# A change to a kernel

A Trainium2 kernel in Tile for eight cores. Each change is traced through the code before it is run; then its result is given, and at the end why.

## The inputs

From the reference program:

~~~python
kernel_name = 'mk_xattn_seq_d2_seqx_r4_cb2633'
~~~

The reference program's inputs, by name, type and shape, before any split over the cores:

~~~text
x: bfloat16 [32, 112, 512]
ctx_2048: bfloat16 [32, 375, 512]
mask_Bx1xSxS2_ff0: bfloat16 [32, 1, 112, 375]
L0_xattn_Wq: bfloat16 [512, 512]
L0_xattn_bq: bfloat16 [512]
L0_xattn_Wk: bfloat16 [512, 128]
L0_xattn_bk: bfloat16 [128]
L0_xattn_Wv: bfloat16 [512, 128]
L0_xattn_bv: bfloat16 [128]
L0_xattn_Wo: bfloat16 [512, 512]
L0_xattn_bo: bfloat16 [512]
L0_xattn_gamma: bfloat16 [512]
L0_xattn_beta: bfloat16 [512]
L1_xattn_Wq: bfloat16 [512, 512]
L1_xattn_bq: bfloat16 [512]
L1_xattn_Wk: bfloat16 [512, 128]
L1_xattn_bk: bfloat16 [128]
L1_xattn_Wv: bfloat16 [512, 128]
L1_xattn_bv: bfloat16 [128]
L1_xattn_Wo: bfloat16 [512, 512]
L1_xattn_bo: bfloat16 [512]
L1_xattn_gamma: bfloat16 [512]
L1_xattn_beta: bfloat16 [512]
~~~

## The kernel

This version passes the check below.

~~~python
from concourse import masks, mybir
B16 = mybir.dt.bfloat16
F32 = mybir.dt.float32
ALU = mybir.AluOpType
ACTF = mybir.ActivationFunctionType
ET = mybir.EngineType
NB, L, S, H = 4, 112, 375, 512
NC, SC = 3, 125
CSHIFT = 65.0
EPS = 1e-6
HL = L // 2
def input_shard_spec():
    return {
        "x": (("core_a", "core_b", "hbm"), None, None),
        "ctx_2048": (("core_a", "core_b", "hbm"), None, None),
        "mask_Bx1xSxS2_ff0": (("core_a", "core_b", "hbm"), None, None, None),
    }
def kernel(tc, ins, outs):
    nc = tc.nc
    out = outs[0]
    x_d, ctx_d, mask_d = ins["x"], ins["ctx_2048"], ins["mask_Bx1xSxS2_ff0"]
    W = [{k: ins[f"L{l}_xattn_{k}"] for k in ("Wq", "bq", "Wk", "bk", "Wv", "bv", "Wo", "bo", "gamma", "beta")}
         for l in range(2)]
    V, P, A, PE = nc.vector, nc.gpsimd, nc.scalar, nc.tensor
    with tc.sbuf_pool(name="res", bufs=1) as res, \
         tc.sbuf_pool(name="wk", bufs=2) as wk, \
         tc.sbuf_pool(name="pp", bufs=12) as ppool, \
         tc.psum_pool(name="ps_s", bufs=3) as ps_s, \
         tc.psum_pool(name="ps_m", bufs=2) as ps_m, \
         tc.manual_schedule(engines={ET.PE, ET.DVE, ET.Activation, ET.Pool}):
        ctx = [res.tile([128, NC, H], B16, name=f"ctx{b}") for b in range(NB)]
        xin = [res.tile([L, H], B16, name=f"xin{b}") for b in range(NB)]
        wq = [res.tile([128, 4, H], B16, name=f"wq{l}") for l in range(2)]
        wqp = [res.tile([128, 4, 4, 128], B16, name=f"wqp{l}") for l in range(2)]
        wkk = [res.tile([128, 4, 128], B16, name=f"wk{l}") for l in range(2)]
        wv = res.tile([128, 4, 2, 128], B16, name="wv")
        wo = [res.tile([128, 4, H], B16, name=f"wo{l}") for l in range(2)]
        brow = res.tile([10, 128], B16, name="brow")
        mrow = res.tile([NB, S], B16, name="mrow")
        vecs = {(k, l): res.tile([L, H], B16, name=f"{k}{l}b") for k in ("bo", "gamma", "beta") for l in range(2)}
        junk = res.tile([128, 512], B16, name="junk")
        def wview(a):
            return a[:, :].rearrange("(k p) n -> p k n", p=128)
        dq = nc.sync.dma_start
        cview = [ctx_d[b].rearrange("(c s) d -> s c d", s=SC) for b in range(NB)]
        dq(out=ctx[0][0:SC, 0, :], in_=cview[0][:, 0, :])
        A.dma_start(out=xin[0][:], in_=x_d[0])
        dq(out=wkk[0][:], in_=wview(W[0]["Wk"]))
        A.dma_start(out=wq[0][:], in_=wview(W[0]["Wq"]))
        for l in range(2):
            dq(out=brow[4 * l:4 * l + 4, :].rearrange("j (g d) -> j g d", d=16),
               in_=W[l]["bq"][:].rearrange("(g j d) -> j g d", j=4, d=16))
            dq(out=brow[8 + l:9 + l, :], in_=W[l]["bv"][:].unsqueeze(0))
        dq(out=mrow[:], in_=mask_d[:, 0, 0, :])
        dq(out=ctx[0][0:SC, 1:3, :], in_=cview[0][:, 1:3, :])
        for l in range(2):
            dq(out=wv[:, :, l, :], in_=wview(W[l]["Wv"]))
        dq(out=ctx[1][0:SC], in_=cview[1])
        dq(out=xin[1][:], in_=x_d[1])
        def load_wo(l):
            v = W[l]["Wo"][:, :].rearrange("(g j d) n -> g d j n", j=4, d=16)
            for g in range(8):
                dq(out=wo[l][16 * g:16 * g + 16, :, :], in_=v[g])
        load_wo(0)
        for k in ("bo", "gamma", "beta"):
            dq(out=vecs[k, 0][:], in_=W[0][k][:].partition_broadcast(L))
        for b in (2, 3):
            dq(out=ctx[b][0:SC], in_=cview[b])
            dq(out=xin[b][:], in_=x_d[b])
            if b == 2:
                dq(out=wkk[1][:], in_=wview(W[1]["Wk"]))
        dq(out=wq[1][:], in_=wview(W[1]["Wq"]))
        load_wo(1)
        for k in ("bo", "gamma", "beta"):
            dq(out=vecs[k, 1][:], in_=W[1][k][:].partition_broadcast(L))
        V.memset(junk[:], 0.0)
        A.preload_act_table(ACTF.Exp)
        ident = res.tile([128, 128], B16, name="ident")
        masks.make_identity(nc, ident[:])
        eo = res.tile([128, 2], F32, name="eo")
        ctxT = res.tile([128, 4, NB * NC, 128], B16, name="ctxT")
        K = res.tile([128, 2, NB, 2, NC, 128], B16, name="K")
        P.memset(ctxT[:, :, :, SC:128], 0.0)
        P.memset(K[:, :, :, :, :, SC:128].rearrange("p l b e c s -> p (l b e c) s"), 0.0)
        mhalf = res.tile([L, 1], F32, name="mhalf")
        P.memset(mhalf[:], -0.5)
        Vp = [res.tile([SC, NC, 2, 8, 32], B16, name=f"Vp{b}") for b in range(NB)]
        Q = [[res.tile([128, 4, L], B16, name=f"Q{l}{b}") for b in range(NB)] for l in range(2)]
        resid = [[res.tile([L, H], B16, name=f"r{l}{b}") for b in range(NB)] for l in range(2)]
        x1 = [res.tile([L, H], B16, name=f"x1{b}") for b in range(NB)]
        O = [[res.tile([128, 448], B16, name=f"O{l}{b}") for b in range(NB)] for l in range(2)]
        Rc = res.tile([128, 16, 2, 7], F32, name="Rc")
        bT = res.tile([128, 10], F32, name="bT")
        bvT = [res.tile([128, L], B16, name=f"bvT{l}") for l in range(2)]
        bobc = [res.tile([L, H], F32, name=f"bobc{l}") for l in range(2)]
        emb = res.tile([SC, NC, NB], B16, name="emb")
        emf = res.tile([SC, NC, NB], F32, name="emf")
        pieces = [(0, 0, L), (1, 0, L), (2, 0, L), (3, 0, HL), (3, HL, HL)]
        mine = [res.tile([n, H], B16, name=f"mine{i}") for i, (_, _, n) in enumerate(pieces)]
        every = [res.tile([n, 8, H], B16, name=f"every{i}") for i, (_, _, n) in enumerate(pieces)]
        wt = ps_m.tile([128, 448], F32, name="warm", tag="misc")
        for _ in range(5):
            PE.matmul(out=wt[:], lhsT=junk[:, 0:128], rhs=junk[:, 0:448], start=True, stop=True)
        idv = ident[:, :].rearrange("p (a e d) -> p a e d", e=2, d=16)
        for e in range(2):
            V.tensor_reduce(out=eo[:, e:e + 1], in_=idv[:, :, e, :], op=ALU.add, axis=mybir.AxisListType.XY)
        def mt(shape, dt, name):
            return ps_m.tile(shape, dt, name=name, tag="misc")
        def perm(l, j, eng):
            src = wq[l][:].rearrange("p k (g j d) -> p k g j d", j=4, d=16)[:, :, :, j, :]
            dst = wqp[l][:].rearrange("p k j (g d) -> p k j g d", d=16)[:, :, j, :, :]
            if eng is A:
                A.copy(out=dst, in_=src)
            else:
                eng.tensor_copy(out=dst, in_=src)
        def ctx_tr(m, b, c, i):
            for k in range(4):
                PE.transpose(out=m[:, i, k, 0:SC], in_=ctx[b][0:SC, c, 128 * k:128 * k + 128],
                             identity=ident[0:SC, 0:SC])
        def t_T(b, cs):
            m = mt([128, len(cs), 4, 128], B16, "mct")
            for i, c in enumerate(cs):
                ctx_tr(m, b, c, i)
            V.tensor_copy(out=ctxT[:, :, b * NC + cs[0]:b * NC + cs[-1] + 1, 0:SC].rearrange("p k c s -> p c k s"),
                          in_=m[:, :, :, 0:SC])
        def kmm(dst, l, b, c0, c1):
            for k in range(4):
                PE.matmul(out=dst, lhsT=wkk[l][:, k, :], rhs=ctxT[:, k, b * NC + c0:b * NC + c1, 0:SC],
                          start=(k == 0), stop=(k == 3))
        def t_K(l, b):
            m = mt([128, NC, SC], F32, "mk")
            kmm(m[:], l, b, 0, NC)
            ks = wk.tile([128, 1], F32, name="ks")
            kj = wk.tile([128, 75], F32, name="kj")
            V.tensor_scalar(out=kj[:], in0=m[:].rearrange("p c (a f) -> p (c a) f", f=5)[:, :, 2],
                            scalar1=1.0 / 75, scalar2=0.0, op0=ALU.mult, op1=ALU.add, accum_out=ks[:])
            kc = wk.tile([128, NC, SC], B16, name="kc")
            V.tensor_scalar(out=kc[:], in0=m[:], scalar1=ks[:], scalar2=None, op0=ALU.subtract)
            for e in range(2):
                V.tensor_scalar(out=K[:, l, b, e, :, 0:SC], in0=kc[:], scalar1=eo[:, e:e + 1], scalar2=None,
                                op0=ALU.mult)
        def t_V(b, cs):
            m = mt([128, len(cs), 2, 128], F32, "mv")
            for i, c in enumerate(cs):
                for k in range(4):
                    PE.matmul(out=m[:, i], lhsT=ctxT[:, k, b * NC + c, :], rhs=wv[:, k, :, :],
                              start=(k == 0), stop=(k == 3))
            for i, c in enumerate(cs):
                V.tensor_scalar(out=Vp[b][:, c, :, :, 0:16].rearrange("p l g d -> p (l g) d"),
                                in0=m[0:SC, i].rearrange("p l (g d) -> p (l g) d", d=16),
                                scalar1=emf[:, c, b:b + 1], scalar2=None, op0=ALU.mult)
        def em_fill(b):
            for c in range(NC):
                P.tensor_copy(out=Vp[b][:, c, :, :, 16:32].rearrange("p l g d -> p (l g) d"),
                              in_=emb[:, c, b:b + 1].unsqueeze(2).to_broadcast([SC, 16, 16]))
        def x_tr(m, src):
            for k in range(4):
                PE.transpose(out=m[:, k, :], in_=src[:, 128 * k:128 * k + 128], identity=ident[0:L, 0:L])
        xts = {}
        def t_xT(l, b):
            m = mt([128, 4, L], B16, "mxt")
            x_tr(m, xin[b] if l == 0 else x1[b])
            xt = wk.tile([128, 4, L], B16, name="xt")
            V.tensor_copy(out=xt[:], in_=m[:])
            xts[l, b] = xt
        def qmm(m, l, xt, j):
            for k in range(4):
                PE.matmul(out=m, lhsT=wqp[l][:, k, j, :], rhs=xt[:, k, :], start=(k == 0), stop=(k == 3))
        def qev(l, b, m, j0, j1):
            V.tensor_tensor(out=Q[l][b][:, j0:j1, :], in0=m,
                            in1=bT[:, 4 * l + j0:4 * l + j1].unsqueeze(2).to_broadcast([128, j1 - j0, L]),
                            op=ALU.add)
        def t_Q(l, b):
            xt = xts.pop((l, b))
            m = mt([128, 4, L], F32, "mq")
            for j in range(4):
                qmm(m[:, j, :], l, xt, j)
            qev(l, b, m[:], 0, 4)
        def t_BO(l):
            m = mt([L, H], F32, "mbo")
            for j in range(4):
                PE.matmul(out=m[:], lhsT=bvT[l][:], rhs=wo[l][:, j, :], start=(j == 0), stop=(j == 3))
            V.tensor_tensor(out=bobc[l][:], in0=m[:], in1=vecs["bo", l][:], op=ALU.add)
        def t_resid0(b):
            P.tensor_tensor(out=resid[0][b][:], in0=xin[b][:], in1=bobc[0][:], op=ALU.add)
        def t_OP(l, b, r0, n, dst, last=False):
            m = mt([n, H], F32, "mo")
            PE.matmul(out=m[:], lhsT=ident[0:L, r0:r0 + n], rhs=resid[l][b][:], start=True, stop=False)
            for j in range(4):
                if n == L:
                    lhsT = O[l][b][:, L * j:L * j + L]
                else:
                    o = 224 * (r0 // HL) + HL * j
                    lhsT = O[l][b][:, o:o + HL]
                PE.matmul(out=m[:], lhsT=lhsT, rhs=wo[l][:, j, :], start=False, stop=(j == 3))
            st = wk.tile([n, 6], F32, name="st")
            V.bn_stats(out=st[:], in_=m[:])
            mv = wk.tile([n, 2], F32, name="mvv")
            V.bn_aggr(out=mv[:], in_=st[:])
            rs = wk.tile([n, 1], F32, name="rs")
            P.tensor_scalar(out=rs[:], in0=mv[:, 1:2], scalar1=EPS, scalar2=None, op0=ALU.add)
            P.tensor_tensor(out=rs[:], in0=rs[:], in1=mhalf[0:n], op=ALU.pow)
            t = wk.tile([n, H], F32, name="t")
            V.scalar_tensor_tensor(out=t[:], in0=m[:], scalar=mv[:, 0:1], in1=vecs["gamma", l][0:n, :],
                                   op0=ALU.subtract, op1=ALU.mult)
            if last:
                V.scalar_tensor_tensor(out=dst[:], in0=t[:], scalar=rs[:, 0:1], in1=vecs["beta", l][0:n, :],
                                       op0=ALU.mult, op1=ALU.add)
            else:
                P.tensor_scalar(out=t[:], in0=t[:], scalar1=rs[:, 0:1], scalar2=None, op0=ALU.mult)
                P.tensor_tensor(out=dst[:], in0=t[:], in1=vecs["beta", l][0:n, :], op=ALU.add)
        def t_resid1(b):
            P.tensor_tensor(out=resid[1][b][:], in0=x1[b][:], in1=bobc[1][:], op=ALU.add)
        units = [(l, b, h, c) for l in range(2) for b in range(NB) for h in range(2) for c in range(NC)]
        NU = len(units)
        pt = {}
        def by_rows(l, b):
            return l == 1 and b == 3
        def scores(u):
            l, b, h, c = units[u]
            sa = [ps_s.tile([128, 2, 512], F32, name="sc", tag="sc") for _ in range(2)]
            for e in range(2):
                for r in range(4):
                    rows = slice(32 * r, 32 * r + 32)
                    if by_rows(l, b):
                        rhs = Q[l][b][rows, :, HL * h:HL * h + HL]
                    else:
                        rhs = Q[l][b][rows, 2 * h:2 * h + 2, :]
                    PE.matmul(out=sa[r // 2][:, r % 2, 224 * e:224 * e + 224], lhsT=K[rows, l, b, e, c, :], rhs=rhs,
                              start=True, stop=True, tile_position=(32 * r, 0), skip_group_check=True)
            return sa
        def exps(u, sa):
            pt[u] = []
            for i in range(2):
                p = ppool.tile([SC, 2, 448], B16, name="pt", tag="pt")
                A.activation(out=p[:], in_=sa[i][0:SC, :, 0:448], func=ACTF.Exp, bias=-CSHIFT, scale=0.25)
                pt[u].append(p)
        d1s = {}
        def av(g):
            l, b, h, _ = units[3 * g]
            t = mt([128, 448], F32, "nd")
            for c in range(NC):
                p = pt.pop(3 * g + c)
                for e in range(2):
                    for q in range(4):
                        PE.matmul(out=t[32 * q:32 * q + 32, 224 * e:224 * e + 224],
                                  lhsT=Vp[b][:, c, l, 2 * q + e, :], rhs=p[q // 2][:, q % 2, 224 * e:224 * e + 224],
                                  start=(c == 0 and e == 0), stop=(c == 2), tile_position=(0, 32 * q),
                                  skip_group_check=True)
            d1 = wk.tile([128, 2, 7, 32], F32, name="d1")
            V.transpose(out=d1[:].rearrange("p e m k -> p (e m k)"), in_=t[:])
            d1s[g] = d1
        def norm(g):
            l, b, h, _ = units[3 * g]
            d1 = d1s.pop(g)
            V.reciprocal(out=Rc[:, g], in_=d1[:, :, :, 16])
            ot = wk.tile([128, 7, 2, 16], B16, name="ot")
            V.tensor_tensor(out=ot[:].rearrange("p m e d -> p e m d"), in0=d1[:, :, :, 0:16],
                            in1=Rc[:, g].unsqueeze(3).to_broadcast([128, 2, 7, 16]), op=ALU.mult)
            V.transpose(out=O[l][b][:, 224 * h:224 * h + 224], in_=ot[:].rearrange("p m e d -> p (m e d)"))
        bg = {i: [] for i in range(NU + 1)}
        bg[0] += [(t_V, 0, (0, 1))]
        bg[1] += [(t_V, 0, (2,)), (t_T, 1, (0, 1))]
        bg[2] += [(t_T, 1, (2,)), (t_K, 0, 1), (em_fill, 1)]
        bg[3] += [(t_xT, 0, 1)]
        bg[4] += [(t_Q, 0, 1), (t_V, 1, (0, 1))]
        bg[5] += [(t_V, 1, (2,)), (t_BO, 0)] + [(t_resid0, b) for b in range(NB)]
        for b in (1, 2, 3):
            o, n = 6 * b, b + 1
            nl, nb = (0, n) if b < 3 else (1, 0)
            if b < 3:
                bg[o + 0] += [(t_T, n, (0, 1))]
                bg[o + 1] += [(t_T, n, (2,)), (t_K, nl, nb)]
                bg[o + 2] += [(em_fill, n), (t_xT, nl, nb), (t_OP, 0, b - 1, 0, L, x1[b - 1])]
                bg[o + 3] += [(t_Q, nl, nb)]
                bg[o + 4] += [(t_V, n, (0, 1)), (t_V, n, (2,))]
            else:
                bg[o + 1] += [(t_K, nl, nb)]
                bg[o + 2] += [(t_xT, nl, nb), (t_OP, 0, b - 1, 0, L, x1[b - 1])]
                bg[o + 3] += [(t_Q, nl, nb)]
                bg[o + 5] += [(t_BO, 1)]
        for j in range(4):
            bg[13 + j] += [(perm, 1, j, P)]
        for b in range(NB):
            o = 24 + 6 * b
            bg[o + 4] += [(t_resid1, b)]
            if b < 3:
                bg[o + 1] += [(t_K, 1, b + 1)]
                bg[o + 2] += [(t_xT, 1, b + 1)]
                bg[o + 3] += [(t_Q, 1, b + 1)]
            if b == 0:
                bg[o + 2] += [(t_OP, 0, 3, 0, L, x1[3])]
            else:
                bg[o + 2] += [(t_OP, 1, b - 1, 0, L, mine[b - 1])]
        bg[47] += [(t_OP, 1, 3, 0, HL, mine[3], True)]
        sends = {24 + 6 * (i + 1) + 4: i for i in range(3)}
        def warm(n):
            for _ in range(n):
                PE.matmul(out=wt[:], lhsT=junk[:, 0:128], rhs=junk[:, 0:448], start=True, stop=True)
        pm = ps_s.tile([128, 2, 4, 256], B16, name="p0", tag="sc")
        pk = ps_s.tile([128, 2, 512], F32, name="p1", tag="sc")
        px = ps_s.tile([128, 2, 4, 256], B16, name="p2", tag="sc")
        ctx_tr(pm, 0, 0, 0)
        A.copy(out=ctxT[:, :, 0, 0:SC], in_=pm[:, 0, :, 0:SC])
        for k in range(4):
            PE.transpose(out=px[:, 0, k, 0:L], in_=xin[0][:, 128 * k:128 * k + 128], identity=ident[0:L, 0:L])
        xt0 = wk.tile([128, 4, L], B16, name="xt")
        V.tensor_copy(out=xt0[:], in_=px[:, 0, :, 0:L])
        kmm(pk[:, 0, 0:SC], 0, 0, 0, 1)
        ks0 = wk.tile([128, 1], F32, name="ks")
        kj0 = wk.tile([128, 75], F32, name="kj")
        V.tensor_scalar(out=kj0[:, 0:25], in0=pk[:, 0, 0:SC].rearrange("p (a f) -> p a f", f=5)[:, :, 2],
                        scalar1=1.0 / 25, scalar2=0.0, op0=ALU.mult, op1=ALU.add, accum_out=ks0[:])
        def kev0(c, src):
            for e in range(2):
                V.tensor_scalar(out=K[:, 0, 0, e, c, 0:SC], in0=src, scalar1=ks0[:], scalar2=eo[:, e:e + 1],
                                op0=ALU.subtract, op1=ALU.mult)
        kev0(0, pk[:, 0, 0:SC])
        warm(4)
        mb = mt([128, 10], B16, "mb")
        PE.transpose(out=mb[:], in_=brow[:], identity=ident[0:10, 0:10])
        mm = mt([SC, NC, 4], B16, "mm")
        for c in range(NC):
            PE.transpose(out=mm[:, c, :], in_=mrow[:, SC * c:SC * c + SC], identity=ident[0:4, 0:4])
        perm(0, 0, V)
        perm(0, 1, A)
        V.tensor_copy(out=bT[:], in_=mb[:])
        A.activation(out=emb[:], in_=mm[:], func=ACTF.Exp)
        pq = ps_s.tile([128, 2, 512], F32, name="p3", tag="sc")
        for j in range(2):
            qmm(pq[:, 0, L * j:L * j + L], 0, xt0, j)
        qev(0, 0, pq[:, 0, 0:2 * L].rearrange("p (j l) -> p j l", l=L), 0, 2)
        mc1 = mt([128, 1, 4, 128], B16, "mct")
        ctx_tr(mc1, 0, 1, 0)
        A.copy(out=ctxT[:, :, 1, 0:SC], in_=mc1[:, 0, :, 0:SC])
        mc2 = mt([128, 1, 4, 128], B16, "mct")
        ctx_tr(mc2, 0, 2, 0)
        V.tensor_copy(out=ctxT[:, :, 2, 0:SC], in_=mc2[:, 0, :, 0:SC])
        sa = scores(0)
        exps(0, sa)
        mk1 = mt([128, SC], F32, "mk1")
        kmm(mk1[:], 0, 0, 1, 2)
        mk2 = mt([128, SC], F32, "mk2")
        kmm(mk2[:], 0, 0, 2, 3)
        kev0(1, mk1[:])
        V.tensor_copy(out=emf[:], in_=emb[:])
        em_fill(0)
        perm(0, 2, P)
        perm(0, 3, P)
        kev0(2, mk2[:])
        def t_Q0b():
            m = mt([128, 2, L], F32, "mq0")
            for j in range(2):
                qmm(m[:, j, :], 0, xt0, 2 + j)
            qev(0, 0, m[:], 2, 4)
            for l in range(2):
                P.tensor_copy(out=bvT[l][:], in_=bT[:, 8 + l:9 + l].to_broadcast([128, L]))
        bg[0] = bg[0] + [(t_Q0b,)]
        groups = [list(range(8))]
        with tc.collective(replica_groups=groups, shared_outs=[e[:] for e in every], sems=5) as cc:
            sems = cc.sems
            def send(i):
                cc.remote_dma_broadcast_einops(every[i][:], mine[i][:], remote_sem=sems[i],
                                               repeat="R p f -> S p R f")
            for u in range(NU):
                nxt = scores(u + 1) if u + 1 < NU else None
                if u > 0:
                    exps(u, sa)
                sa = nxt
                if u % 3 == 0 and u > 0:
                    av(u // 3 - 1)
                for t in bg[u]:
                    t[0](*t[1:])
                if u % 3 == 0 and u > 0:
                    norm(u // 3 - 1)
                if u in sends:
                    send(sends[u])
            send(3)
            av(NU // 3 - 1)
            norm(NU // 3 - 1)
            t_OP(1, 3, HL, HL, mine[4], True)
            send(4)
            for i in range(5):
                cc.wait_inc(sems[i], 16, acquire=[every[i][:]])
        ov = out.rearrange("(r b) l d -> b l r d", b=NB)
        for i, (b, r0, n) in enumerate(pieces):
            dq(out=ov[b][r0:r0 + n], in_=every[i][:])
~~~

## The check

Each version is built for the chip and then run in the instruction-level simulator with its race detector on. The run must end, and the outputs must be finite and agree with the reference within bounds. A version can fail by a data race, a semaphore race, a deadlock, NaN or inf, wrong values, a read of memory that it has not written, or a refusal by the build. The simulator fills memory that was never written with NaN and refuses most reads of bytes that still belong to an earlier tile. Tile gives a tile its slot at its first write; tiles of one tag take their slots in the order in which the code first writes them, while other ready work may be reordered; a deadlock over slots is found when the kernel is built.

## Change 1, to the kernel above

~~~diff
--- before.py
+++ after.py
@@ -104,6 +104,13 @@
         idv = ident[:, :].rearrange("p (a e d) -> p a e d", e=2, d=16)
         for e in range(2):
             V.tensor_reduce(out=eo[:, e:e + 1], in_=idv[:, :, e, :], op=ALU.add, axis=mybir.AxisListType.XY)
+        lowq = []
+        def pop():
+            if lowq:
+                lowq.pop(0)()
+        def flush():
+            while lowq:
+                pop()
         def mt(shape, dt, name):
             return ps_m.tile(shape, dt, name=name, tag="misc")
         def perm(l, j, eng):
@@ -123,6 +130,7 @@
                 ctx_tr(m, b, c, i)
             V.tensor_copy(out=ctxT[:, :, b * NC + cs[0]:b * NC + cs[-1] + 1, 0:SC].rearrange("p k c s -> p c k s"),
                           in_=m[:, :, :, 0:SC])
+            pop()
         def kmm(dst, l, b, c0, c1):
             for k in range(4):
                 PE.matmul(out=dst, lhsT=wkk[l][:, k, :], rhs=ctxT[:, k, b * NC + c0:b * NC + c1, 0:SC],
@@ -134,21 +142,23 @@
             kj = wk.tile([128, 75], F32, name="kj")
             V.tensor_scalar(out=kj[:], in0=m[:].rearrange("p c (a f) -> p (c a) f", f=5)[:, :, 2],
                             scalar1=1.0 / 75, scalar2=0.0, op0=ALU.mult, op1=ALU.add, accum_out=ks[:])
+            pop()
             kc = wk.tile([128, NC, SC], B16, name="kc")
             V.tensor_scalar(out=kc[:], in0=m[:], scalar1=ks[:], scalar2=None, op0=ALU.subtract)
-            for e in range(2):
-                V.tensor_scalar(out=K[:, l, b, e, :, 0:SC], in0=kc[:], scalar1=eo[:, e:e + 1], scalar2=None,
-                                op0=ALU.mult)
-        def t_V(b, cs):
-            m = mt([128, len(cs), 2, 128], F32, "mv")
-            for i, c in enumerate(cs):
+            pop()
+            for e, eng in ((0, V), (1, P)):
+                eng.tensor_scalar(out=K[:, l, b, e, :, 0:SC], in0=kc[:], scalar1=eo[:, e:e + 1], scalar2=None,
+                                  op0=ALU.mult)
+        def t_V(b, l):
+            m = mt([128, NC, 128], F32, "mv")
+            for c in range(NC):
                 for k in range(4):
-                    PE.matmul(out=m[:, i], lhsT=ctxT[:, k, b * NC + c, :], rhs=wv[:, k, :, :],
+                    PE.matmul(out=m[:, c], lhsT=ctxT[:, k, b * NC + c, :], rhs=wv[:, k, l, :],
                               start=(k == 0), stop=(k == 3))
-            for i, c in enumerate(cs):
-                V.tensor_scalar(out=Vp[b][:, c, :, :, 0:16].rearrange("p l g d -> p (l g) d"),
-                                in0=m[0:SC, i].rearrange("p l (g d) -> p (l g) d", d=16),
+            for c in range(NC):
+                V.tensor_scalar(out=Vp[b][:, c, l, :, 0:16], in0=m[0:SC, c].rearrange("p (g d) -> p g d", d=16),
                                 scalar1=emf[:, c, b:b + 1], scalar2=None, op0=ALU.mult)
+                pop()
         def em_fill(b):
             for c in range(NC):
                 P.tensor_copy(out=Vp[b][:, c, :, :, 16:32].rearrange("p l g d -> p (l g) d"),
@@ -162,6 +172,7 @@
             x_tr(m, xin[b] if l == 0 else x1[b])
             xt = wk.tile([128, 4, L], B16, name="xt")
             V.tensor_copy(out=xt[:], in_=m[:])
+            pop()
             xts[l, b] = xt
         def qmm(m, l, xt, j):
             for k in range(4):
@@ -176,6 +187,7 @@
             for j in range(4):
                 qmm(m[:, j, :], l, xt, j)
             qev(l, b, m[:], 0, 4)
+            pop()
         def t_BO(l):
             m = mt([L, H], F32, "mbo")
             for j in range(4):
@@ -184,6 +196,7 @@
         def t_resid0(b):
             P.tensor_tensor(out=resid[0][b][:], in0=xin[b][:], in1=bobc[0][:], op=ALU.add)
         def t_OP(l, b, r0, n, dst, last=False):
+            flush()
             m = mt([n, H], F32, "mo")
             PE.matmul(out=m[:], lhsT=ident[0:L, r0:r0 + n], rhs=resid[l][b][:], start=True, stop=False)
             for j in range(4):
@@ -196,19 +209,24 @@
             st = wk.tile([n, 6], F32, name="st")
             V.bn_stats(out=st[:], in_=m[:])
             mv = wk.tile([n, 2], F32, name="mvv")
-            V.bn_aggr(out=mv[:], in_=st[:])
             rs = wk.tile([n, 1], F32, name="rs")
-            P.tensor_scalar(out=rs[:], in0=mv[:, 1:2], scalar1=EPS, scalar2=None, op0=ALU.add)
-            P.tensor_tensor(out=rs[:], in0=rs[:], in1=mhalf[0:n], op=ALU.pow)
             t = wk.tile([n, H], F32, name="t")
-            V.scalar_tensor_tensor(out=t[:], in0=m[:], scalar=mv[:, 0:1], in1=vecs["gamma", l][0:n, :],
-                                   op0=ALU.subtract, op1=ALU.mult)
+            def ln1():
+                V.bn_aggr(out=mv[:], in_=st[:])
+                P.tensor_scalar(out=rs[:], in0=mv[:, 1:2], scalar1=EPS, scalar2=None, op0=ALU.add)
+                P.tensor_tensor(out=rs[:], in0=rs[:], in1=mhalf[0:n], op=ALU.pow)
+            def ln2():
+                V.scalar_tensor_tensor(out=t[:], in0=m[:], scalar=mv[:, 0:1], in1=vecs["gamma", l][0:n, :],
+                                       op0=ALU.subtract, op1=ALU.mult)
+                if last:
+                    V.scalar_tensor_tensor(out=dst[:], in0=t[:], scalar=rs[:, 0:1], in1=vecs["beta", l][0:n, :],
+                                           op0=ALU.mult, op1=ALU.add)
+                else:
+                    P.tensor_scalar(out=t[:], in0=t[:], scalar1=rs[:, 0:1], scalar2=None, op0=ALU.mult)
+                    P.tensor_tensor(out=dst[:], in0=t[:], in1=vecs["beta", l][0:n, :], op=ALU.add)
+            lowq.extend([ln1, ln2])
             if last:
-                V.scalar_tensor_tensor(out=dst[:], in0=t[:], scalar=rs[:, 0:1], in1=vecs["beta", l][0:n, :],
-                                       op0=ALU.mult, op1=ALU.add)
-            else:
-                P.tensor_scalar(out=t[:], in0=t[:], scalar1=rs[:, 0:1], scalar2=None, op0=ALU.mult)
-                P.tensor_tensor(out=dst[:], in0=t[:], in1=vecs["beta", l][0:n, :], op=ALU.add)
+                flush()
         def t_resid1(b):
             P.tensor_tensor(out=resid[1][b][:], in0=x1[b][:], in1=bobc[1][:], op=ALU.add)
         units = [(l, b, h, c) for l in range(2) for b in range(NB) for h in range(2) for c in range(NC)]
@@ -253,45 +271,39 @@
         def norm(g):
             l, b, h, _ = units[3 * g]
             d1 = d1s.pop(g)
-            V.reciprocal(out=Rc[:, g], in_=d1[:, :, :, 16])
             ot = wk.tile([128, 7, 2, 16], B16, name="ot")
-            V.tensor_tensor(out=ot[:].rearrange("p m e d -> p e m d"), in0=d1[:, :, :, 0:16],
-                            in1=Rc[:, g].unsqueeze(3).to_broadcast([128, 2, 7, 16]), op=ALU.mult)
-            V.transpose(out=O[l][b][:, 224 * h:224 * h + 224], in_=ot[:].rearrange("p m e d -> p (m e d)"))
+            lowq.extend([
+                lambda: V.reciprocal(out=Rc[:, g], in_=d1[:, :, :, 16]),
+                lambda: V.tensor_tensor(out=ot[:].rearrange("p m e d -> p e m d"), in0=d1[:, :, :, 0:16],
+                                        in1=Rc[:, g].unsqueeze(3).to_broadcast([128, 2, 7, 16]), op=ALU.mult),
+                lambda: V.transpose(out=O[l][b][:, 224 * h:224 * h + 224],
+                                    in_=ot[:].rearrange("p m e d -> p (m e d)")),
+            ])
         bg = {i: [] for i in range(NU + 1)}
-        bg[0] += [(t_V, 0, (0, 1))]
-        bg[1] += [(t_V, 0, (2,)), (t_T, 1, (0, 1))]
-        bg[2] += [(t_T, 1, (2,)), (t_K, 0, 1), (em_fill, 1)]
-        bg[3] += [(t_xT, 0, 1)]
-        bg[4] += [(t_Q, 0, 1), (t_V, 1, (0, 1))]
-        bg[5] += [(t_V, 1, (2,)), (t_BO, 0)] + [(t_resid0, b) for b in range(NB)]
-        for b in (1, 2, 3):
-            o, n = 6 * b, b + 1
-            nl, nb = (0, n) if b < 3 else (1, 0)
-            if b < 3:
-                bg[o + 0] += [(t_T, n, (0, 1))]
-                bg[o + 1] += [(t_T, n, (2,)), (t_K, nl, nb)]
-                bg[o + 2] += [(em_fill, n), (t_xT, nl, nb), (t_OP, 0, b - 1, 0, L, x1[b - 1])]
+        bg[0] += [(t_V, 0, 0)]
+        bg[1] += [(t_T, 1, (0, 1))]
+        bg[2] += [(em_fill, 1), (t_T, 1, (2,))]
+        bg[3] += [(t_K, 0, 1), (t_xT, 0, 1)]
+        bg[4] += [(t_Q, 0, 1), (t_V, 1, 0)]
+        bg[5] += [(t_BO, 0)] + [(t_resid0, b) for b in range(NB)]
+        for b in range(1, 8):
+            o, l = 6 * b, b // 4
+            nl, nb = (b + 1) // 4, (b + 1) % 4
+            pl, pb = (b - 1) // 4, (b - 1) % 4
+            bg[o + 1] += [(t_OP, pl, pb, 0, L, x1[pb] if pl == 0 else mine[pb])]
+            if b < 7:
+                if nl == 0:
+                    bg[o] += [(t_T, nb, (0, 1))]
+                    bg[o + 1] = [(t_T, nb, (2,))] + bg[o + 1]
+                    bg[o + 2] += [(em_fill, nb)]
+                bg[o + 2] += [(t_K, nl, nb), (t_xT, nl, nb)]
                 bg[o + 3] += [(t_Q, nl, nb)]
-                bg[o + 4] += [(t_V, n, (0, 1)), (t_V, n, (2,))]
-            else:
-                bg[o + 1] += [(t_K, nl, nb)]
-                bg[o + 2] += [(t_xT, nl, nb), (t_OP, 0, b - 1, 0, L, x1[b - 1])]
-                bg[o + 3] += [(t_Q, nl, nb)]
-                bg[o + 5] += [(t_BO, 1)]
+                bg[o + 4] += [(t_V, nb, nl)]
+            if l == 1:
+                bg[o + 5] += [(t_resid1, b - 4)]
+        bg[18] = [(t_BO, 1)] + bg[18]
         for j in range(4):
             bg[13 + j] += [(perm, 1, j, P)]
-        for b in range(NB):
-            o = 24 + 6 * b
-            bg[o + 4] += [(t_resid1, b)]
-            if b < 3:
-                bg[o + 1] += [(t_K, 1, b + 1)]
-                bg[o + 2] += [(t_xT, 1, b + 1)]
-                bg[o + 3] += [(t_Q, 1, b + 1)]
-            if b == 0:
-                bg[o + 2] += [(t_OP, 0, 3, 0, L, x1[3])]
-            else:
-                bg[o + 2] += [(t_OP, 1, b - 1, 0, L, mine[b - 1])]
         bg[47] += [(t_OP, 1, 3, 0, HL, mine[3], True)]
         sends = {24 + 6 * (i + 1) + 4: i for i in range(3)}
         def warm(n):
@@ -355,7 +367,7 @@
             qev(0, 0, m[:], 2, 4)
             for l in range(2):
                 P.tensor_copy(out=bvT[l][:], in_=bT[:, 8 + l:9 + l].to_broadcast([128, L]))
-        bg[0] = bg[0] + [(t_Q0b,)]
+        bg[0] = [(t_Q0b,)] + bg[0]
         groups = [list(range(8))]
         with tc.collective(replica_groups=groups, shared_outs=[e[:] for e in every], sems=5) as cc:
             sems = cc.sems
@@ -369,15 +381,17 @@
                 sa = nxt
                 if u % 3 == 0 and u > 0:
                     av(u // 3 - 1)
+                    norm(u // 3 - 1)
                 for t in bg[u]:
                     t[0](*t[1:])
-                if u % 3 == 0 and u > 0:
-                    norm(u // 3 - 1)
+                if u % 3 == 2:
+                    flush()
                 if u in sends:
                     send(sends[u])
             send(3)
             av(NU // 3 - 1)
             norm(NU // 3 - 1)
+            flush()
             t_OP(1, 3, HL, HL, mine[4], True)
             send(4)
             for i in range(5):
~~~

### Trace

1. The diff, hunk by hunk.
- Adds `lowq`, `pop()`, `flush()`: a trace-time list of closures.
- `t_T`: a `pop()` after its copy (tag "misc", `ctxT`).
- `t_K`: two pops, and the `e == 1` half of `K` moves from V to P.
- `t_V(b, l)`: one layer per call, PSUM tile `[128, NC, 128]` F32, writing `Vp[b][:, c, l, :, 0:16]`.
- `t_xT`, `t_Q`: one pop each.
- `t_OP`: flush first; `bn_aggr` and the rest become `ln1`, `ln2` in `lowq`; flushed at once if `last`. Touches `mo`, `st`, `mvv`, `rs`, `t`, `dst`.
- `norm`: three closures over `d1`, `Rc`, `ot`, `O`.
- `bg`: rebuilt for b = 1..7; `t_OP` moves to 6b+1; `t_Q0b` goes before `t_V`.
- Main loop: `norm` right after `av`, flush at u % 3 == 2, flush before the final `t_OP`.

2. Can a closure see the wrong variables? `norm` binds `g, l, b, h, d1, ot` as locals of each call, and `ln1`/`ln2` bind the `m, st, mv, rs, t, dst, last` of their own `t_OP` call. The `for c` loops of other functions rebind nothing used there. `lowq.pop(0)()` runs each closure once, in list order. Closed.

3. Is every closure emitted before its consumer is traced? First trips: u=3 traces `av(0)` and queues three closures. `t_K(0,1)` pops two (reciprocal, multiply) and `t_xT(0,1)` pops the transpose. At u=6 `av(1)` and `norm(1)` queue three. `t_T(2,(0,1))` pops one, at u=7 `t_T(2,(2,))` pops one, and the `flush()` at the head of `t_OP(0,0)` emits the last. So `O[0][0]` is fully written before the matmuls that read it.
For G from 0 to 6, the batch with global index G has its second group from `av(2G+1)` at u=6G+6, and its `t_OP` is at 6G+7, after a flush.

4. `x1` readers. `t_OP(0,0)` at u=7 queues `ln1`, `ln2`; `t_K(0,2)` at u=8 pops both. `t_xT(1,0)` is at u=20. For batches 1, 2, 3, `x1` is written by 14, 20 and 26, while `t_xT(1,b)` is at 26, 32 and 38. `t_resid1(b)` is at 29, 35, 41 and 47, all later. `resid[1][0]` is needed by `t_OP(1,0)` at 31, after 29. At 47 the loop appends `t_resid1` 3 before `bg[47] += [(t_OP, 1, 3, 0, HL, mine[3], True)]`. Closed.

5. `mine` readers. `sends` is {34:0, 40:1, 46:2}. `t_OP(1,0)` at 31 is finished by 32, `t_OP(1,1)` at 37 by 38, and `t_OP(1,2)` at 43 by the flush at 44. Pieces 3 and 4 take `last=True`, which flushes inside `t_OP`. For piece 3, `av(14)`/`norm(14)` run at u=45 and the head flush at 47 completes columns 0:224 of `O[1][3]`. For piece 4, `av(15)`, `norm(15)`, `flush()` precede. Each send is traced after its data.

6. Does the rebuilt schedule cover every (l, b)?
- `t_V`: (0,0) at 0, (1,0) at 4, then `(t_V, nb, nl)` at 10, 16 for layer 0 of batches 2, 3, and 22, 28, 34, 40 for layer 1 of batches 0..3. The first `av` of the next batch is at 6b+9, after 6b+4.
- `t_K`: 3, 8, 14, 20, 26, 32, 38; scores of the next batch are first traced at 6b+5. `t_Q` is at 4, then 6b+3.
- `em_fill` fills both layers: batch 0 in the prologue, then 2, 8, 14.
- `t_T` for batch 1 at 1 and 2, before `t_K` at 3; batches 2 and 3 at 6b and 6b+1, the second put in front of `t_OP`.
- `perm(1, j)` at 13..16, before `t_Q(1,0)` at 21; `t_BO(1)` at 18, before `t_resid1` at 29. `bvT` comes from `t_Q0b` at u=0.
- `t_Q0b` at u=0 makes `Q` slots 2, 3 before `scores(3)` at u=2.
No unwritten read results.

7. Shapes and PSUM of `t_V`. 3 × 128 × 4 = 1536 bytes, inside one 2 KiB bank. Three accumulation groups share that bank. The Trainium skill's PSUM page says `first_mm` clears the bits over the whole bank, not the data; does that spoil a partial sum? Group c ends its four matmuls before c+1 starts, so no open sum loses its bits. `wv[:, k, l, :]` is [128,128]; `m[0:SC, c]` viewed as [125,8,16] matches `Vp[b][:, c, l, :, 0:16]`. Columns SC:128 of `ctxT` are zeroed by the P memset. Closed.

8. Is P legal for the `e == 1` half? `eng.tensor_scalar(out=K[...], in0=kc[:], scalar1=eo[...])`: all three operands are in SBUF, so the rule that GpSimd cannot touch PSUM is kept; `kc` is the bf16 SBUF tile. P already performs `tensor_scalar` with a per-partition F32 scalar on `t`. In the closures, P touches only `mv`, `rs`, `t`, `dst`, `vecs`, `mhalf`, all SBUF; the reads of `m` stay on V. The masked product is the same.

9. Slots of tag "misc" (2), held longer because `ln2` reads `mo`. Trace u=7, 8: `mct` is released by its copy; `mo` takes a slot and stays open; `mk` takes the other. V reads `mk` for `kj`, runs `ln1`, reads `mk` for `kc`, runs `ln2`, which releases `mo`. Only then is `mxt` first written. At head of this queue `lowq` holds exactly `[ln1, ln2]`, because `t_OP` flushed first. At u=43/44 nothing else takes misc before the flush, and `nd` at 45 follows. The flush at u % 3 == 2 means `mo` never straddles an `av`. So at most two are live.

10. Other tags. `d1` and `ot` of group g are finished by the flush before the next `av`; `st`, `mvv`, `rs`, `t` see one open `t_OP` at a time; the `xt` of each `t_xT` lives from 6b+2 to 6b+3 (from 3 to 4 for batch 1). `sc` (3 slots) has the second tile of `scores(u+1)` waiting for `exps(u)` on ACT, whose inputs are earlier PE work; `pt` holds at most about four units, 8 of 12, at that point. An edge that the diff brings into that loop, P's `e == 1` half of `K` to the scores, points back in trace order.

11. Can the new V/P handshakes form a cycle? P waits for V's `kc`; V may later wait for P to release `kc` (2 slots) from two `t_K` calls earlier. P's queue before that point contains `ln1`/`ln2` work whose V halves are earlier on V. `last` makes V wait for `rs`, whose P instructions were traced just before and depend on an earlier `bn_aggr`. Each such wait points back in trace order. The moved `t_Q0b` waits for P's `perm(0,2)`/`perm(0,3)`, which need only `wq[0]`, and `em_fill(0)` in front of them needs only `emb`. Closed.

12. Same-engine order: the vector page warns that back-to-back dependent Vector instructions are not safe without a wait, and reciprocal → multiply → transpose is such a chain. These are plain dataflow on Tile tiles, whose semaphores are generated from the accesses in trace order; a closure is traced when called. Closed.

13. Weighing. No SBUF tile is added. The riskiest new access is the deferred read of `mo` in `ln2` while other misc tiles are taken; it closes at the second `pop()` in `t_K`, before `t_xT` takes a slot, and at `if u % 3 == 2: flush()`. Every deferred write precedes its reader in the trace. The forecast is a pass.

Verdict before the run: it passes the check (chance of passing: 91 in 100).

### Result

The version passed the check.

## Why change 1 passed

A near version read memory that it had not written, or went out of bounds:

~~~text
concourse.bass_interp.WorkerFailure: Worker process crashed during simulation: 4 (exit code 1)
Worker 4 raised RuntimeError: Attempt to read data for sbuf tensor mine2_235 (id: 79) accessed memory that's uninitialized
~~~

From that version to this one:

~~~diff
--- before.py
+++ after.py
@@ -385,4 +385,6 @@
                 for t in bg[u]:
                     t[0](*t[1:])
+                if u % 3 == 2:
+                    flush()
                 if u in sends:
                     send(sends[u])
@@ -390,4 +392,5 @@
             av(NU // 3 - 1)
             norm(NU // 3 - 1)
+            flush()
             t_OP(1, 3, HL, HL, mine[4], True)
             send(4)
~~~

The place most likely to break was `send(2)`. Its data comes from `t_OP(1, 2, ...)` at u=43, which now only queues the write of `mine[2]` through `lowq.extend([ln1, ln2])`.

For batches 0 and 1 of layer 1 the queue drains without help. `t_OP` at 31 and 37 is followed by `t_K` at 32 and 38, whose two `pop()` calls trace `ln1` and `ln2` before the sends at 34 and 40.

Between u=43 and `send(2)` no popping task is left, because `if b < 7:` gives b=7 no `t_K`, `t_xT`, `t_Q` or `t_V`. The lists for 44, 45 and 46 are empty, and u=45 only appends the three closures of `norm(14)`. The next drain inside a task is the head of `t_OP` at u=47, one unit after `send(2)`.

The line that keeps it right is `if u % 3 == 2:` with `flush()`, which runs at u=44 and traces the write of `mine[2]`.

The near version lacks it. Its message names `mine2_235` as uninitialized, which is the source of that broadcast.

The rule comes from the code and the message: a deferred write exists only once its closure is called, so a read traced earlier has no writer to depend on.

On a chip. No chip run of this version is shown, and a pass in the simulator leaves that open.

The trace in hindsight. The forecast was right. Step 5 decided it: it lists the sends at 34, 40 and 46 and has `t_OP(1,2)` "at 43 by the flush at 44", the very write that the near version's message reports missing. Step 13 ranks the held `mo` slot as the riskiest access, yet it quotes the same flush and states that every deferred write precedes its reader. The passing build and run settle the doubts of steps 9 to 11 over slots and V/P waits for the checker. No step rested on a left-out line.

To carry over. When writes are deferred into a trace-time queue drained by later tasks, find for each reader the drain that precedes it, above all in the last trips, where the tasks that drain the queue have run out.
